# A change to a kernel

A Trainium2 kernel in Tile for eight cores. Each change is traced through the code before it is run; then its result is given, and at the end why.

## The inputs

From the reference program:

~~~python
kernel_name = 'mk_vit_tower_cls_d1_tok_img768_r4_cfebbf'
~~~

The reference program's inputs, by name, type and shape, before any split over the cores:

~~~text
x: bfloat16 [64, 3, 96, 96]
cls_tok: bfloat16 [1, 1, 192]
L0_tok_W: bfloat16 [192, 768]
L0_tok_b: bfloat16 [192]
L0_attn_W_Q: bfloat16 [12, 192, 64]
L0_attn_b_Q: bfloat16 [12, 64]
L0_attn_W_K: bfloat16 [12, 192, 64]
L0_attn_b_K: bfloat16 [12, 64]
L0_attn_W_V: bfloat16 [12, 192, 64]
L0_attn_b_V: bfloat16 [12, 64]
L0_attn_W_O: bfloat16 [12, 64, 192]
L0_attn_b_O: bfloat16 [192]
L0_ffn_gate_w: bfloat16 [192, 8]
L0_ffn_gate_b: bfloat16 [8]
L0_ffn_w1: bfloat16 [8, 192, 768]
L0_ffn_b1: bfloat16 [8, 768]
L0_ffn_w2: bfloat16 [8, 768, 192]
L0_ffn_b2: bfloat16 [8, 192]
~~~

## The kernel

This version passes the check below.

~~~python
import numpy as np
import ml_dtypes
import concourse.bass as bass
import concourse.tile as tile
from concourse import mybir
from concourse.libnrt import PhysicalAddress, logical_to_physical_core_id
from concourse.kernels.custom_comms.operand import get_peer_info
F32 = mybir.dt.float32
BF16 = mybir.dt.bfloat16
ACT = mybir.ActivationFunctionType
ALU = mybir.AluOpType
AX = mybir.AxisListType
ET = mybir.EngineType
NB = 8
S = 37
NT = NB * S
HT = NT // 2
M = HT // 2
D = 192
DP = 96
NH = 12
HP = 6
FF = 768
NE = 8
EPS = 1e-5
def input_shard_spec():
    return {"x": (("core_a", "core_b", "hbm"), None, None, None)}
C_ID, C_NID, C_MASK, C_TRI, C_W = 0, 128, 256, 320, 360
R_INC, R_IOTA, R_SEL, R_W = 0, M, M + 64, M + 64 + 512
CAP = 64
def _constants():
    c = np.zeros((128, C_W), np.float32)
    c[:, C_ID:C_ID + 128] = np.eye(128)
    c[:, C_NID:C_NID + 128] = -np.eye(128)
    for h in range(2):
        for q in range(S):
            r = 64 * h + q
            c[r, C_MASK + q] = -800.0
            c[r, C_TRI:C_TRI + S] = 1000.0 * (np.arange(S) > q)
    return c.astype(ml_dtypes.bfloat16)
def _route_constants():
    c = np.zeros((128, R_W), np.float32)
    c[:, R_INC:R_INC + M] = np.arange(128)[:, None] <= np.arange(M)[None, :]
    c[:, R_IOTA:R_IOTA + CAP] = 1 + np.arange(CAP)
    for g in range(4):
        for h in range(2):
            c[8 + 2 * g + h, R_SEL + 128 * g + 64 * h:R_SEL + 128 * g + 64 * h + 64] = 1.0
    return c.astype(ml_dtypes.bfloat16)
def _indicator():
    c = np.zeros((2, NB, S), np.float32)
    c[0, :, 1:] = 1.0
    c[1, :, 0] = 1.0
    return c.reshape(2, NT).astype(ml_dtypes.bfloat16)
def kernel(tc, ins, outs):
    nc = tc.nc
    ins = {k: v[tuple(slice(None) for _ in v.shape)] for k, v in ins.items()}
    out = outs[0][:, :, :]
    consts = nc.inline_tensor(_constants())
    rconsts = nc.inline_tensor(_route_constants())
    slotno = nc.inline_tensor((1.0 + np.arange(128) % CAP).astype(np.float32).reshape(128, 1))
    indic = nc.inline_tensor(_indicator())
    nc.scalar.preload_act_table_set("natural_log_exp_and_others")
    with tc.sbuf_pool(name="w", bufs=1) as wp, tc.sbuf_pool(name="t", bufs=3) as tp, tc.sbuf_pool(name="g", bufs=16) as gp, \
            tc.psum_pool(name="ps", bufs=3) as pp, tc.psum_pool(name="sm", bufs=1) as pp1, tc.psum_pool(name="ps2", bufs=2) as pp2:
        def ps(shape, dt=F32):
            return pp.tile(shape, dt, name="bank")
        def ps1(shape, dt=F32):
            return pp1.tile(shape, dt, name="small")
        warm = wp.tile([128, 512], BF16, name="warm")
        nc.vector.memset(warm[:], 0.0)
        eps = wp.tile([128, 1], F32, name="eps")
        nc.vector.memset(eps[:], EPS)
        half = wp.tile([128, 2], F32, name="half")
        nc.gpsimd.memset(half[:], -0.5)
        ones = wp.tile([128, 128], BF16, name="ones")
        nc.gpsimd.memset(ones[:], 1.0)
        wqkv = [wp.tile([128, NH, 2, 64], BF16, name="w" + nm) for nm in "QKV"]
        xT = [wp.tile([128, 2, HT + 32], BF16, name=f"xT{q}") for q in range(2)]
        nc.gpsimd.memset(wqkv[0][DP:128], 0.0)
        for q in range(2):
            nc.gpsimd.memset(xT[q][0:DP, :, HT:HT + 32], 0.0)
            nc.gpsimd.memset(xT[q][DP:128], 0.0)
            nc.gpsimd.memset(xT[q][DP:DP + 1, 0, 0:HT], 1.0)
        xr = [wp.tile([72, 16, 6, 16], BF16, name=f"x0{q}") for q in range(2)]
        def load_pixels(q):
            nc.sync.dma_start(out=xr[q][:].rearrange("p k j w -> p (k j w)"),
                              in_=ins["x"][4 * q:4 * q + 4].rearrange("b c (i k) w -> (b c i) (k w)", k=16))
        cst = wp.tile([128, C_W], BF16, name="cst")
        ident = cst[:, C_ID:C_ID + 128]
        wt = [wp.tile([128, FF], BF16, name="wt0"), wp.tile([64, FF], BF16, name="wt1")]
        ind = wp.tile([128, NT], BF16, name="ind")
        tb = wp.tile([128, D], BF16, name="tb")
        nc.vector.memset(tb[:], 0.0)
        nc.vector.memset(ind[:], 0.0)
        nc.vector.memset(wqkv[1][DP:128], 0.0)
        nc.vector.memset(wqkv[2][DP:128], 0.0)
        load_pixels(0)
        nc.scalar.dma_start(out=cst[:], in_=consts[:, :])
        nc.sync.dma_start(out=wt[0][:], in_=ins["L0_tok_W"][0:128, :])
        nc.scalar.dma_start(out=wt[1][:], in_=ins["L0_tok_W"][128:192, :])
        nc.sync.dma_start(out=tb[0:1], in_=ins["L0_tok_b"].rearrange("(a d) -> a d", a=1))
        nc.scalar.dma_start(out=tb[1:2], in_=ins["cls_tok"][0])
        nc.scalar.dma_start(out=ind[0:2, :], in_=indic[:, :])
        load_pixels(1)
        for w, nm in zip(wqkv, "QKV"):
            nc.sync.dma_start(out=w[0:DP].rearrange("p h j e -> p h (j e)"),
                              in_=ins["L0_attn_W_" + nm].rearrange("h (p j) e -> p h (j e)", j=2))
            nc.gpsimd.dma_start(out=w[DP:DP + 1, :, 0, :], in_=ins["L0_attn_b_" + nm].rearrange("(a h) e -> a h e", a=1))
        bO = wp.tile([128, D], BF16, name="bO")
        nc.gpsimd.dma_start(out=bO[:], in_=ins["L0_attn_b_O"].rearrange("(a d) -> a d", a=1).broadcast_to([128, D]))
        wO = wp.tile([128, HP, D], BF16, name="wO")
        nc.sync.dma_start(out=wO[:], in_=ins["L0_attn_W_O"].rearrange("(g h) e d -> (h e) g d", h=2))
        gw = wp.tile([DP + 1, 2, NE], BF16, name="gw")
        nc.gpsimd.dma_start(out=gw[0:DP], in_=ins["L0_ffn_gate_w"].rearrange("(p j) e -> p j e", j=2))
        nc.gpsimd.dma_start(out=gw[DP:DP + 1, 0, :], in_=ins["L0_ffn_gate_b"].rearrange("(a e) -> a e", a=1))
        b2 = wp.tile([128, D], BF16, name="b2")
        nc.gpsimd.memset(b2[:], 0.0)
        nc.gpsimd.dma_start(out=b2[0:NE, :], in_=ins["L0_ffn_b2"])
        w1 = wp.tile([DP + 1, NE, 2, FF], BF16, name="w1")
        w2 = wp.tile([128, NE, 6, D], BF16, name="w2")
        nc.gpsimd.dma_start(out=w1[DP:DP + 1, :, 0, :], in_=ins["L0_ffn_b1"].rearrange("(a e) h -> a e h", a=1))
        rc = wp.tile([128, R_W], BF16, name="rc")
        nc.sync.dma_start(out=rc[:], in_=rconsts[:, :])
        slot = wp.tile([128, 1], F32, name="slot")
        nc.gpsimd.dma_start(out=slot[:], in_=slotno[:, :])
        for e in range(NE):
            nc.sync.dma_start(out=w1[0:DP, e], in_=ins["L0_ffn_w1"][e].rearrange("(p j) h -> p j h", j=2))
            nc.sync.dma_start(out=w2[:, e], in_=ins["L0_ffn_w2"][e].rearrange("(k p) d -> p k d", p=128))
        XT = wp.tile([128, 2, 3, NB, S], BF16, name="XT")
        nc.vector.memset(XT[:, :, :, :, 0:1], 0.0)
        uT = [wp.tile([DP + 1, 2, HT], BF16, name=f"uT{q}") for q in range(2)]
        for q in range(2):
            nc.gpsimd.memset(uT[q][DP:DP + 1, 0, :], 1.0)
        Xe = [wp.tile([DP + 1, 2, NE * CAP], BF16, name=f"Xe{q}") for q in range(2)]
        for t in Xe:
            nc.gpsimd.memset(t[DP:DP + 1, 0, :], 1.0)
        Ps = [wp.tile([128, HP, 2, 64], BF16, name=f"P{i}") for i in range(4)]
        for P in Ps:
            nc.gpsimd.memset(P[:], 0.0)
        tie = wp.tile([128, 2, NE], F32, name="tie")
        for e in range(NE):
            nc.gpsimd.memset(tie[:, :, e:e + 1], -1e-6 * e)
        gpad = [wp.tile([128, 2, 128], BF16, name=f"gpad{i}") for i in range(2)]
        for g in gpad:
            nc.gpsimd.memset(g[:], 0.0)
        pw = ps([128, 512])
        for _ in range(7):
            nc.tensor.matmul(pw[:], lhsT=warm[:, 0:128], rhs=warm[:], start=True, stop=True, skip_group_check=True)
        wT = wp.tile([128, 6, D], BF16, name="wT")
        def weights_T(k):
            p = ps([128, 2, D], BF16)
            for kk in range(2):
                for i, (h0, hn) in enumerate([(0, 128), (128, 64)]):
                    nc.tensor.transpose(p[:, kk, h0:h0 + hn], wt[i][:, 128 * (k + kk):128 * (k + kk) + 128], ident[0:hn, 0:hn])
            nc.scalar.copy(out=wT[:, k:k + 2, :], in_=p[:])
        def pixels(q):
            x1 = wp.tile([72, 6, 16, 16], BF16, name=f"x1{q}")
            nc.vector.tensor_copy(out=x1[:].rearrange("p j k w -> p k j w"), in_=xr[q][:])
            x1v = x1[:].rearrange("p j k w -> p j (k w)")
            for hf in range(2):
                p = ps([128, 6, 4, 3, 6], BF16)
                for j in range(6):
                    nc.tensor.transpose(p[:, j].rearrange("p b c i -> p (b c i)"), x1v[:, j, 128 * hf:128 * hf + 128], ident[0:72, 0:72])
                for c in range(3):
                    dst = XT[:, hf, c, 4 * q:4 * q + 4, 1:S].rearrange("p b (i j) -> p b i j", j=6)
                    src = p[:, :, :, c, :].rearrange("p j b i -> p b i j")
                    if c == 1:
                        nc.vector.tensor_copy(out=dst, in_=src)
                    else:
                        nc.scalar.copy(out=dst, in_=src)
        def cols(q, a):
            return slice(HT * q + a, HT * q + HT, 2)
        def layernorm(srcs, nm, pool=False):
            mv = tp.tile([128, 2, 2], F32, name="mv")
            for a in range(2):
                st = tp.tile([128, 6], F32, name="st")
                nc.vector.bn_stats(out=st[0:M], in_=srcs[a])
                nc.vector.bn_aggr(out=mv[0:M, a], in_=st[0:M])
            rs = tp.tile([128, 2, 2], F32, name="rs")
            if pool:
                nc.gpsimd.tensor_scalar(out=rs[0:M, 0], in0=mv[0:M, :, 1], scalar1=EPS, scalar2=None, op0=ALU.add)
                nc.gpsimd.tensor_tensor(out=rs[0:M, 1], in0=rs[0:M, 0], in1=half[0:M], op=ALU.pow)
            else:
                nc.scalar.activation(out=rs[0:M, 0], in_=mv[0:M, :, 1], func=ACT.Ln, bias=eps[0:M])
                nc.scalar.activation(out=rs[0:M, 1], in_=rs[0:M, 0], func=ACT.Exp, scale=-0.5)
            nm1 = tp.tile([128, 1], F32, name="nm1")
            nc.vector.scalar_tensor_tensor(out=nm1[0:M], in0=mv[0:M, 1, 0:1], scalar=-1.0, in1=rs[0:M, 1, 1:2], op0=ALU.mult, op1=ALU.mult)
            ys = [tp.tile([128, D], BF16, name=f"{nm}{a}") for a in range(2)]
            nc.scalar.activation(out=ys[1][0:M], in_=srcs[1], func=ACT.Identity, scale=rs[0:M, 1, 1:2], bias=nm1[0:M])
            nc.vector.tensor_scalar(out=ys[0][0:M], in0=srcs[0], scalar1=mv[0:M, 0, 0:1], scalar2=rs[0:M, 1, 0:1],
                                    op0=ALU.subtract, op1=ALU.mult)
            return ys
        def to_columns(ys, dst, eng):
            p = ps1([DP, 2, 2, M], BF16)
            for a in range(2):
                yv = ys[a][0:M].rearrange("t (p j) -> t j p", j=2)
                for j in range(2):
                    nc.tensor.transpose(p[:, j, a, :], yv[:, j], ident[0:M, 0:M])
            eng(out=dst[0:DP, :, 0:HT].rearrange("p j (m a) -> p j m a", a=2),
                in_=p[:].rearrange("p j a m -> p j m a"))
        h0 = [None] * 2
        def embed(q):
            p = ps([128, 2, D])
            for a in range(2):
                for k in range(6):
                    nc.tensor.matmul(p[0:M, a], lhsT=XT[:, k % 2, k // 2].rearrange("p b s -> p (b s)")[:, cols(q, a)],
                                     rhs=wT[:, k, :], start=k == 0, stop=False)
                nc.tensor.matmul(p[0:M, a], lhsT=ind[:, cols(q, a)], rhs=tb[:], start=False, stop=True)
            ys = layernorm([p[0:M, a] for a in range(2)], "y")
            h0[q] = wp.tile([128, 2, D], F32, name=f"h0_{q}")
            nc.vector.tensor_add(out=h0[q][0:M], in0=p[0:M], in1=bO[0:M].unsqueeze(1).to_broadcast([M, 2, D]))
            return ys
        qk = wp.tile([128, 2 * HP, NT], BF16, name="qk")
        V = wp.tile([128, NB, HP, 64], BF16, name="V")
        def evac(dve, out, in_):
            if dve:
                nc.vector.tensor_copy(out=out, in_=in_)
            else:
                nc.scalar.copy(out=out, in_=in_)
        def proj_qk(q, s):
            p = ps([128, 3, HT])
            for i in range(3):
                g, kind = divmod(s + i, 2)
                for j in range(2):
                    for hp in range(2):
                        nc.tensor.matmul(p[64 * hp:64 * hp + 64, i], lhsT=wqkv[kind][:, 2 * g + hp, j, :],
                                         rhs=xT[q][:, j, 0:HT], start=j == 0, stop=j == 1, skip_group_check=True)
            evac(q == 0 and s % 2, qk[:, s:s + 3, HT * q:HT * q + HT], p[:])
        def proj_v(b):
            p = ps([128, HP, 64])
            for j in range(2):
                wv = wqkv[2][:, :, j, :].rearrange("p (g h) e -> p h g e", h=2)
                for hp in range(2):
                    nc.tensor.matmul(p[64 * hp:64 * hp + 64], lhsT=xT[b // 4][:, j, S * (b % 4):S * (b % 4) + 64], rhs=wv[:, hp],
                                     start=j == 0, stop=j == 1, skip_group_check=True)
            evac(False, V[:, b], p[:])
        zT = wp.tile([128, HP, NT], BF16, name="zT")
        def sl(pr, i):
            return slice(74 * pr + S * i, 74 * pr + S * i + S)
        def scores(pr):
            sc = pp2.tile([128, 2, 512], F32, name="two")
            scv = sc[:, :, 0:HP * S].rearrange("p h (g k) -> p h g k", k=S)
            for hp in range(2):
                r0 = 64 * hp
                for i in range(2):
                    nc.tensor.matmul(scv[64 * i:64 * i + 64, hp], lhsT=cst[r0:r0 + S, C_MASK:C_MASK + 64],
                                     rhs=cst[r0:r0 + S, C_TRI:C_TRI + S].unsqueeze(1).to_broadcast([S, HP, S]),
                                     start=True, stop=False, skip_group_check=True)
            for g in range(HP):
                for hp in range(2):
                    r0 = 64 * hp
                    for i in range(2):
                        nc.tensor.matmul(scv[64 * i:64 * i + S, hp, g, :], lhsT=qk[r0:r0 + 64, 2 * g, sl(pr, i)],
                                         rhs=qk[r0:r0 + 64, 2 * g + 1, sl(pr, i)], start=False, stop=False, skip_group_check=True)
            mx = tp.tile([128, 2, HP], BF16, name="mx")
            with nc.allow_low_precision(reason="row max rounded to bf16"):
                nc.vector.tensor_reduce(out=mx[:], in_=scv, axis=AX.X, op=ALU.max)
            return scv, mx
        def softmax(pr, scv, mx):
            for hp in range(2):
                nc.tensor.matmul(scv[:, hp], lhsT=cst[:, C_NID:C_NID + 128], rhs=mx[:, hp].unsqueeze(2).to_broadcast([128, HP, S]),
                                 start=False, stop=True, skip_group_check=True)
            P = Ps[pr]
            Pv = P[:, :, :, 0:S].rearrange("p g h k -> p h g k")
            ex = nc.scalar.activation(out=Pv, in_=scv, func=ACT.Exp, scale=0.125)
            sm = tp.tile([128, 2, HP], F32, name="sm")
            nc.vector.tensor_reduce(out=sm[:], in_=Pv, axis=AX.X, op=ALU.add)
            rb = tp.tile([128, 2, HP], BF16, name="rb")
            with nc.allow_low_precision(reason="softmax weights are bf16"):
                nc.vector.reciprocal(out=rb[:], in_=sm[:])
            nc.vector.tensor_tensor(out=Pv, in0=Pv, in1=rb[:].unsqueeze(3).to_broadcast([128, 2, HP, S]), op=ALU.mult)
            return ex
        def turn(pr):
            P = Ps[pr]
            pt = ps([128, HP, 128], BF16)
            for g in range(HP):
                nc.tensor.transpose(pt[:, g, :], P[:, g].rearrange("p h k -> p (h k)"), ident)
            pT = tp.tile([128, HP, 2, S], BF16, name="pT")
            nc.scalar.copy(out=pT[:], in_=pt[:].rearrange("p g (i q) -> p g i q", i=2)[:, :, :, 0:S])
            return pT
        def values(pr, pT):
            z = [ps([128, HP, 2, S]) for _ in range(2)]
            for g in range(HP):
                for i in range(2):
                    for hp in range(2):
                        r0 = 64 * hp
                        nc.tensor.matmul(z[hp][r0:r0 + 64, g, i, :], lhsT=V[r0:r0 + S, 2 * pr + i, g, :],
                                         rhs=pT[r0:r0 + S, g, i, :], start=True, stop=True, skip_group_check=True)
            zd = zT[:, :, 74 * pr:74 * pr + 74].rearrange("p g (i q) -> p g i q", i=2)
            nc.vector.tensor_copy(out=zd[0:64], in_=z[0][0:64])
            nc.scalar.copy(out=zd[64:128], in_=z[1][64:128])
        h1 = [None] * 2
        def attn_out(q):
            p = ps([128, 2, D])
            for a in range(2):
                for g in range(HP):
                    nc.tensor.matmul(p[0:M, a], lhsT=zT[:, g, cols(q, a)], rhs=wO[:, g, :], start=g == 0, stop=g == HP - 1)
            h = wp.tile([128, 2, D], F32, name=f"h1_{q}")
            nc.vector.tensor_add(out=h[0:M], in0=p[0:M], in1=h0[q][0:M])
            h1[q] = h
            return layernorm([h[0:M, a] for a in range(2)], "u", pool=q == 1)
        lgs = [None] * 2
        def logits(q, us):
            to_columns(us, uT[q], nc.vector.tensor_copy)
            p = ps1([128, 2, NE])
            for a in range(2):
                for j in range(2):
                    r = DP + 1 - j
                    nc.tensor.matmul(p[0:M, a], lhsT=uT[q][0:r, j, a:HT:2], rhs=gw[0:r, j, :], start=j == 0, stop=j == 1)
            lg = tp.tile([128, 2, NE], F32, name="lg")
            nc.vector.tensor_add(out=lg[0:M], in0=p[0:M], in1=tie[0:M])
            top = tp.tile([128, 2, 8], F32, name="top")
            for a in range(2):
                nc.vector.max(out=top[0:M, a], in_=lg[0:M, a])
            sel = tp.tile([128, 2, NE], BF16, name="sel")
            nc.vector.tensor_tensor(out=sel[0:M], in0=lg[0:M], in1=top[0:M, :, 1:2].to_broadcast([M, 2, NE]), op=ALU.is_ge)
            lgs[q] = (lg, top, sel)
        G = [[wp.tile([128, NE, CAP], BF16, name=f"G{q}{a}") for a in range(2)] for q in range(2)]
        def positions(q):
            lg, top, sel = lgs[q]
            p = ps1([128, 2, NE])
            nc.tensor.matmul(p[0:M, 0], lhsT=rc[0:M, R_INC:R_INC + M], rhs=sel[0:M, 0], start=True, stop=True)
            nc.tensor.matmul(p[0:M, 1], lhsT=ones[0:M, 0:M], rhs=sel[0:M, 0], start=True, stop=False)
            nc.tensor.matmul(p[0:M, 1], lhsT=rc[0:M, R_INC:R_INC + M], rhs=sel[0:M, 1], start=False, stop=True)
            pos = gpad[q][0:M, :, NE:2 * NE]
            nc.vector.tensor_mul(out=pos, in0=p[0:M], in1=sel[0:M])
            for a in range(2):
                nc.vector.tensor_tensor(out=G[q][a][0:M], in0=rc[0:M, R_IOTA:R_IOTA + CAP].unsqueeze(1).to_broadcast([M, NE, CAP]),
                                        in1=gpad[q][0:M, a, NE:2 * NE].unsqueeze(2).to_broadcast([M, NE, CAP]), op=ALU.is_equal)
        def gather(q, us):
            for j in range(2):
                p = ps([128, NE * CAP])
                for a in range(2):
                    nc.tensor.matmul(p[0:DP], lhsT=us[a][0:M].rearrange("t (p j) -> t j p", j=2)[:, j],
                                     rhs=G[q][a][0:M].rearrange("t e s -> t (e s)"), start=a == 0, stop=a == 1)
                evac(j, Xe[q][0:DP, j], p[0:DP])
        def gate_values(q):
            lg, top, sel = lgs[q]
            t = tp.tile([128, 2, 1], F32, name="th")
            if q == 0:
                e2 = tp.tile([128, 2, 1], F32, name="e2")
                nc.vector.tensor_sub(out=e2[0:M], in0=top[0:M, :, 1:2], in1=top[0:M, :, 0:1])
                nc.scalar.activation(out=e2[0:M], in_=e2[0:M], func=ACT.Exp)
                d1 = tp.tile([128, 2, 1], F32, name="d1")
                nc.vector.tensor_scalar(out=d1[0:M], in0=e2[0:M], scalar1=1.0, scalar2=None, op0=ALU.add)
                nc.vector.reciprocal(out=d1[0:M], in_=d1[0:M])
                nc.vector.tensor_scalar(out=t[0:M], in0=d1[0:M], scalar1=2.0, scalar2=1.0, op0=ALU.mult, op1=ALU.subtract)
            else:
                nc.vector.tensor_sub(out=t[0:M], in0=top[0:M, :, 0:1], in1=top[0:M, :, 1:2])
                nc.scalar.activation(out=t[0:M], in_=t[0:M], func=ACT.Tanh, scale=0.5)
            g2 = tp.tile([128, 2, 1], F32, name="g2")
            nc.vector.tensor_scalar(out=g2[0:M], in0=t[0:M], scalar1=-0.5, scalar2=0.5, op0=ALU.mult, op1=ALU.add)
            s1 = tp.tile([128, 2, NE], F32, name="s1")
            nc.vector.tensor_tensor(out=s1[0:M], in0=lg[0:M], in1=top[0:M, :, 0:1].to_broadcast([M, 2, NE]), op=ALU.is_ge)
            nc.vector.tensor_mul(out=s1[0:M], in0=s1[0:M], in1=t[0:M].to_broadcast([M, 2, NE]))
            s2 = tp.tile([128, 2, NE], F32, name="s2")
            nc.vector.tensor_mul(out=s2[0:M], in0=sel[0:M], in1=g2[0:M].to_broadcast([M, 2, NE]))
            nc.vector.tensor_add(out=gpad[q][0:M, :, 0:NE], in0=s1[0:M], in1=s2[0:M])
        def scatter_weights(q):
            p = ps1([128, 2, M], BF16)
            for a in range(2):
                nc.tensor.transpose(p[:, a], gpad[q][0:M, a], ident[0:M, 0:M])
            gT = tp.tile([128, 2, M], BF16, name="gT")
            nc.vector.tensor_copy(out=gT[:], in_=p[:])
            pg = ps1([128, 4, NE])
            for g in range(4):
                for a in range(2):
                    nc.tensor.matmul(pg[:, g], lhsT=G[q][a][0:M, 2 * g:2 * g + 2].rearrange("t e s -> t (e s)"),
                                     rhs=gpad[q][0:M, a, 0:NE], start=a == 0, stop=a == 1)
            gs = tp.tile([128, 4], F32, name="gs")
            pgf = pg[:].rearrange("p g e -> p (g e)")
            for h in range(2):
                nc.vector.tensor_copy(out=gs[64 * h:64 * h + 64], in_=pgf[64 * h:64 * h + 64, h::10])
            GT = tp.tile([128, 4, HT], BF16, name="GT")
            for g2 in range(2):
                p = ps([128, 2, HT])
                for g in range(2):
                    c0 = R_SEL + 128 * (2 * g2 + g)
                    nc.tensor.matmul(p[:, g], lhsT=rc[:, c0:c0 + 128], rhs=gT[:].rearrange("p a m -> p (a m)"),
                                     start=True, stop=True, skip_group_check=True)
                nc.vector.tensor_scalar(out=GT[:, 2 * g2:2 * g2 + 2], in0=p[:], scalar1=slot[:, 0:1], scalar2=None, op0=ALU.is_equal)
            return gT, gs, GT
        def up(q, e):
            p = ps([128, 6, CAP])
            for k in range(6):
                for j in range(2):
                    nc.tensor.matmul(p[:, k], lhsT=w1[0:DP + 1 - j, e, j, 128 * k:128 * k + 128], rhs=Xe[q][0:DP + 1 - j, j, CAP * e:CAP * e + CAP],
                                     start=j == 0, stop=j == 1, skip_group_check=True)
            gl = gp.tile([128, 6, CAP], BF16, name="gl")
            nc.scalar.activation(out=gl[:], in_=p[:], func=ACT.Gelu)
            return gl
        def down(q, g, gl, gs, Y):
            p = ps([128, D])
            for k in range(6):
                for h in range(2):
                    nc.tensor.matmul(p[64 * h:64 * h + 64], lhsT=gl[2 * g + h][:, k, :], rhs=w2[:, 2 * g + h, k, :],
                                     start=k == 0, stop=k == 5, skip_group_check=True)
            if g % 2:
                nc.scalar.mul(out=Y[:, g], in_=p[:], mul=gs[:, g:g + 1])
            else:
                nc.vector.tensor_scalar(out=Y[:, g], in0=p[:], scalar1=gs[:, g:g + 1], scalar2=None, op0=ALU.mult)
        res = wp.tile([128, 2, 2, D], BF16, name="res")
        def combine(q, gT, GT, Y):
            p = ps([128, 2, D])
            for a in range(2):
                nc.tensor.matmul(p[0:M, a], lhsT=gT[:, a], rhs=b2[:], start=True, stop=False)
                for g in range(4):
                    nc.tensor.matmul(p[0:M, a], lhsT=GT[:, g, M * a:M * a + M], rhs=Y[:, g], start=False, stop=g == 3)
            nc.vector.tensor_add(out=res[0:M, q], in0=p[0:M], in1=h1[q][0:M])
        pixels(0)
        for k in range(0, 6, 2):
            weights_T(k)
        ya = embed(0)
        pixels(1)
        to_columns(ya, xT[0], nc.vector.tensor_copy)
        yb = embed(1)
        for s in range(0, 12, 3):
            proj_qk(0, s)
        s0 = scores(0)
        s1 = scores(1)
        to_columns(yb, xT[1], nc.vector.tensor_copy)
        for b in range(4):
            proj_v(b)
        softmax(0, *s0)
        softmax(1, *s1)
        for s in range(0, 12, 3):
            proj_qk(1, s)
        s2 = scores(2)
        s3 = scores(3)
        t0 = turn(0)
        values(0, t0)
        t1 = turn(1)
        values(1, t1)
        for b in range(4, 8):
            proj_v(b)
        ua = attn_out(0)
        softmax(2, *s2)
        last = softmax(3, *s3)
        t2 = turn(2)
        values(2, t2)
        logits(0, ua)
        t3 = turn(3)
        values(3, t3)
        positions(0)
        gather(0, ua)
        gate_values(0)
        wa = scatter_weights(0)
        ub = attn_out(1)
        with tc.issue_after(last.ins):
            gla = [up(0, e) for e in range(4)]
            logits(1, ub)
            gla += [up(0, e) for e in range(4, 6)]
            positions(1)
            gla += [up(0, e) for e in range(6, 8)]
        Ya = wp.tile([128, 4, D], BF16, name="Ya")
        for g in range(4):
            down(0, g, gla, wa[1], Ya)
        combine(0, wa[0], wa[2], Ya)
        gather(1, ub)
        gate_values(1)
        wb = scatter_weights(1)
        glb = [up(1, e) for e in range(8)]
        Yb = wp.tile([128, 4, D], BF16, name="Yb")
        for g in range(4):
            down(1, g, glb, wb[1], Yb)
        combine(1, wb[0], wb[2], Yb)
        recv = [wp.tile([128, 8, 2, D], BF16, name=f"recv{q}") for q in range(2)]
        with tc.collective(replica_groups=[list(range(8))], shared_outs=[r[:] for r in recv], sems=2) as cc:
            for arm in tc.SwitchCoreId([ET.Pool, ET.SP], n=128):
                rank = arm.logical % 8
                base = arm.logical - rank
                if rank:
                    dst = next(PhysicalAddress.from_rid_pnc(arm.pa.rid, q) for q in range(8)
                               if PhysicalAddress.from_rid_pnc(arm.pa.rid, q).to_logical() == base)
                    info = get_peer_info(arm.pa, dst)
                    for q in range(2):
                        cc.remote_dma(recv[q][0:M, rank], res[0:M, q], remote_sem=cc.sems[q], pid=dst.pnc,
                                      routing_id=dst.rid, dma_engine_mask=info.peer_dma_mask)
                else:
                    total = 0
                    for q in range(8):
                        src = PhysicalAddress.from_rid_pnc(arm.pa.rid, q)
                        if src.phys != arm.pa.phys:
                            total += get_peer_info(src, arm.pa).peer_dma_mask.bit_count()
                    cc.wait_entry_barrier(synchronizes=[r[:] for r in recv])
                    ov = out.rearrange("(r q b) s d -> q r (b s d)", r=8, q=2).rearrange("q r (m x) -> m q r x", m=M)
                    for q in range(2):
                        nc.sync.dma_start(out=ov[:, q, 0], in_=res[0:M, q].rearrange("m a d -> m (a d)"))
                        cc.wait_inc(cc.sems[q], total, acquire=[recv[q][:]])
                        for r0, r1 in ((1, 4), (4, 8)):
                            nc.sync.dma_start(out=ov[:, q, r0:r1], in_=recv[q][0:M, r0:r1].rearrange("m r a d -> m r (a d)"))
~~~

## The check

Each version is built for the chip and then run in the instruction-level simulator with its race detector on. The run must end, and the outputs must be finite and agree with the reference within bounds. A version can fail by a data race, a semaphore race, a deadlock, NaN or inf, wrong values, a read of memory that it has not written, or a refusal by the build. The simulator fills memory that was never written with NaN and refuses most reads of bytes that still belong to an earlier tile. Tile gives a tile its slot at its first write; tiles of one tag take their slots in the order in which the code first writes them, while other ready work may be reordered; a deadlock over slots is found when the kernel is built.

## Change 1, to the kernel above

~~~diff
--- before.py
+++ after.py
@@ -7,6 +7,7 @@
 from concourse.kernels.custom_comms.operand import get_peer_info
 F32 = mybir.dt.float32
 BF16 = mybir.dt.bfloat16
+I32 = mybir.dt.int32
 ACT = mybir.ActivationFunctionType
 ALU = mybir.AluOpType
 AX = mybir.AxisListType
@@ -60,7 +61,7 @@
     slotno = nc.inline_tensor((1.0 + np.arange(128) % CAP).astype(np.float32).reshape(128, 1))
     indic = nc.inline_tensor(_indicator())
     nc.scalar.preload_act_table_set("natural_log_exp_and_others")
-    with tc.sbuf_pool(name="w", bufs=1) as wp, tc.sbuf_pool(name="t", bufs=3) as tp, tc.sbuf_pool(name="g", bufs=16) as gp, \
+    with tc.sbuf_pool(name="w", bufs=1) as wp, tc.sbuf_pool(name="t", bufs=3) as tp, tc.sbuf_pool(name="g", bufs=8) as gp, \
             tc.psum_pool(name="ps", bufs=3) as pp, tc.psum_pool(name="sm", bufs=1) as pp1, tc.psum_pool(name="ps2", bufs=2) as pp2:
         def ps(shape, dt=F32):
             return pp.tile(shape, dt, name="bank")
@@ -76,11 +77,9 @@
         nc.gpsimd.memset(ones[:], 1.0)
         wqkv = [wp.tile([128, NH, 2, 64], BF16, name="w" + nm) for nm in "QKV"]
         xT = [wp.tile([128, 2, HT + 32], BF16, name=f"xT{q}") for q in range(2)]
-        nc.gpsimd.memset(wqkv[0][DP:128], 0.0)
-        for q in range(2):
-            nc.gpsimd.memset(xT[q][0:DP, :, HT:HT + 32], 0.0)
-            nc.gpsimd.memset(xT[q][DP:128], 0.0)
-            nc.gpsimd.memset(xT[q][DP:DP + 1, 0, 0:HT], 1.0)
+        nc.gpsimd.memset(wqkv[2][DP:128], 0.0)
+        for w, nm in zip(wqkv, "QKV"):
+            nc.gpsimd.dma_start(out=w[DP:DP + 1, :, 0, :], in_=ins["L0_attn_b_" + nm].rearrange("(a h) e -> a h e", a=1))
         xr = [wp.tile([72, 16, 6, 16], BF16, name=f"x0{q}") for q in range(2)]
         def load_pixels(q):
             nc.sync.dma_start(out=xr[q][:].rearrange("p k j w -> p (k j w)"),
@@ -92,8 +91,8 @@
         tb = wp.tile([128, D], BF16, name="tb")
         nc.vector.memset(tb[:], 0.0)
         nc.vector.memset(ind[:], 0.0)
+        nc.vector.memset(wqkv[0][DP:128], 0.0)
         nc.vector.memset(wqkv[1][DP:128], 0.0)
-        nc.vector.memset(wqkv[2][DP:128], 0.0)
         load_pixels(0)
         nc.scalar.dma_start(out=cst[:], in_=consts[:, :])
         nc.sync.dma_start(out=wt[0][:], in_=ins["L0_tok_W"][0:128, :])
@@ -105,12 +104,13 @@
         for w, nm in zip(wqkv, "QKV"):
             nc.sync.dma_start(out=w[0:DP].rearrange("p h j e -> p h (j e)"),
                               in_=ins["L0_attn_W_" + nm].rearrange("h (p j) e -> p h (j e)", j=2))
-            nc.gpsimd.dma_start(out=w[DP:DP + 1, :, 0, :], in_=ins["L0_attn_b_" + nm].rearrange("(a h) e -> a h e", a=1))
         bO = wp.tile([128, D], BF16, name="bO")
         nc.gpsimd.dma_start(out=bO[:], in_=ins["L0_attn_b_O"].rearrange("(a d) -> a d", a=1).broadcast_to([128, D]))
         wO = wp.tile([128, HP, D], BF16, name="wO")
         nc.sync.dma_start(out=wO[:], in_=ins["L0_attn_W_O"].rearrange("(g h) e d -> (h e) g d", h=2))
         gw = wp.tile([DP + 1, 2, NE], BF16, name="gw")
+        for e in range(NE):
+            nc.gpsimd.memset(gw[DP:DP + 1, 1, e:e + 1], -1e-6 * e)
         nc.gpsimd.dma_start(out=gw[0:DP], in_=ins["L0_ffn_gate_w"].rearrange("(p j) e -> p j e", j=2))
         nc.gpsimd.dma_start(out=gw[DP:DP + 1, 0, :], in_=ins["L0_ffn_gate_b"].rearrange("(a e) -> a e", a=1))
         b2 = wp.tile([128, D], BF16, name="b2")
@@ -130,16 +130,13 @@
         nc.vector.memset(XT[:, :, :, :, 0:1], 0.0)
         uT = [wp.tile([DP + 1, 2, HT], BF16, name=f"uT{q}") for q in range(2)]
         for q in range(2):
-            nc.gpsimd.memset(uT[q][DP:DP + 1, 0, :], 1.0)
+            nc.gpsimd.memset(uT[q][DP:DP + 1], 1.0)
         Xe = [wp.tile([DP + 1, 2, NE * CAP], BF16, name=f"Xe{q}") for q in range(2)]
         for t in Xe:
             nc.gpsimd.memset(t[DP:DP + 1, 0, :], 1.0)
         Ps = [wp.tile([128, HP, 2, 64], BF16, name=f"P{i}") for i in range(4)]
         for P in Ps:
             nc.gpsimd.memset(P[:], 0.0)
-        tie = wp.tile([128, 2, NE], F32, name="tie")
-        for e in range(NE):
-            nc.gpsimd.memset(tie[:, :, e:e + 1], -1e-6 * e)
         gpad = [wp.tile([128, 2, 128], BF16, name=f"gpad{i}") for i in range(2)]
         for g in gpad:
             nc.gpsimd.memset(g[:], 0.0)
@@ -152,10 +149,11 @@
             for kk in range(2):
                 for i, (h0, hn) in enumerate([(0, 128), (128, 64)]):
                     nc.tensor.transpose(p[:, kk, h0:h0 + hn], wt[i][:, 128 * (k + kk):128 * (k + kk) + 128], ident[0:hn, 0:hn])
-            nc.scalar.copy(out=wT[:, k:k + 2, :], in_=p[:])
+            evac(k == 0, wT[:, k:k + 2, :], p[:])
         def pixels(q):
             x1 = wp.tile([72, 6, 16, 16], BF16, name=f"x1{q}")
-            nc.vector.tensor_copy(out=x1[:].rearrange("p j k w -> p k j w"), in_=xr[q][:])
+            eng = nc.gpsimd if q else nc.vector
+            eng.tensor_copy(out=x1[:].rearrange("p j k w -> p k j w"), in_=xr[q][:])
             x1v = x1[:].rearrange("p j k w -> p j (k w)")
             for hf in range(2):
                 p = ps([128, 6, 4, 3, 6], BF16)
@@ -200,7 +198,7 @@
                 in_=p[:].rearrange("p j a m -> p j m a"))
         h0 = [None] * 2
         def embed(q):
-            p = ps([128, 2, D])
+            p = pp2.tile([128, 2, 512], F32, name="two")[:, :, 0:D]
             for a in range(2):
                 for k in range(6):
                     nc.tensor.matmul(p[0:M, a], lhsT=XT[:, k % 2, k // 2].rearrange("p b s -> p (b s)")[:, cols(q, a)],
@@ -268,7 +266,8 @@
             rb = tp.tile([128, 2, HP], BF16, name="rb")
             with nc.allow_low_precision(reason="softmax weights are bf16"):
                 nc.vector.reciprocal(out=rb[:], in_=sm[:])
-            nc.vector.tensor_tensor(out=Pv, in0=Pv, in1=rb[:].unsqueeze(3).to_broadcast([128, 2, HP, S]), op=ALU.mult)
+            eng = nc.vector if pr % 2 else nc.gpsimd
+            eng.tensor_tensor(out=Pv, in0=Pv, in1=rb[:].unsqueeze(3).to_broadcast([128, 2, HP, S]), op=ALU.mult)
             return ex
         def turn(pr):
             P = Ps[pr]
@@ -305,19 +304,18 @@
             p = ps1([128, 2, NE])
             for a in range(2):
                 for j in range(2):
-                    r = DP + 1 - j
-                    nc.tensor.matmul(p[0:M, a], lhsT=uT[q][0:r, j, a:HT:2], rhs=gw[0:r, j, :], start=j == 0, stop=j == 1)
-            lg = tp.tile([128, 2, NE], F32, name="lg")
-            nc.vector.tensor_add(out=lg[0:M], in0=p[0:M], in1=tie[0:M])
+                    nc.tensor.matmul(p[0:M, a], lhsT=uT[q][:, j, a:HT:2], rhs=gw[:, j, :], start=j == 0, stop=j == 1)
             top = tp.tile([128, 2, 8], F32, name="top")
             for a in range(2):
-                nc.vector.max(out=top[0:M, a], in_=lg[0:M, a])
+                nc.vector.max(out=top[0:M, a], in_=p[0:M, a])
             sel = tp.tile([128, 2, NE], BF16, name="sel")
-            nc.vector.tensor_tensor(out=sel[0:M], in0=lg[0:M], in1=top[0:M, :, 1:2].to_broadcast([M, 2, NE]), op=ALU.is_ge)
-            lgs[q] = (lg, top, sel)
+            nc.vector.tensor_tensor(out=sel[0:M], in0=p[0:M], in1=top[0:M, :, 1:2].to_broadcast([M, 2, NE]), op=ALU.is_ge)
+            s1 = tp.tile([128, 2, NE], F32, name="s1")
+            nc.vector.tensor_tensor(out=s1[0:M], in0=p[0:M], in1=top[0:M, :, 0:1].to_broadcast([M, 2, NE]), op=ALU.is_ge)
+            lgs[q] = (s1, top, sel)
         G = [[wp.tile([128, NE, CAP], BF16, name=f"G{q}{a}") for a in range(2)] for q in range(2)]
         def positions(q):
-            lg, top, sel = lgs[q]
+            sel = lgs[q][2]
             p = ps1([128, 2, NE])
             nc.tensor.matmul(p[0:M, 0], lhsT=rc[0:M, R_INC:R_INC + M], rhs=sel[0:M, 0], start=True, stop=True)
             nc.tensor.matmul(p[0:M, 1], lhsT=ones[0:M, 0:M], rhs=sel[0:M, 0], start=True, stop=False)
@@ -335,7 +333,7 @@
                                      rhs=G[q][a][0:M].rearrange("t e s -> t (e s)"), start=a == 0, stop=a == 1)
                 evac(j, Xe[q][0:DP, j], p[0:DP])
         def gate_values(q):
-            lg, top, sel = lgs[q]
+            s1, top, sel = lgs[q]
             t = tp.tile([128, 2, 1], F32, name="th")
             if q == 0:
                 e2 = tp.tile([128, 2, 1], F32, name="e2")
@@ -350,8 +348,6 @@
                 nc.scalar.activation(out=t[0:M], in_=t[0:M], func=ACT.Tanh, scale=0.5)
             g2 = tp.tile([128, 2, 1], F32, name="g2")
             nc.vector.tensor_scalar(out=g2[0:M], in0=t[0:M], scalar1=-0.5, scalar2=0.5, op0=ALU.mult, op1=ALU.add)
-            s1 = tp.tile([128, 2, NE], F32, name="s1")
-            nc.vector.tensor_tensor(out=s1[0:M], in0=lg[0:M], in1=top[0:M, :, 0:1].to_broadcast([M, 2, NE]), op=ALU.is_ge)
             nc.vector.tensor_mul(out=s1[0:M], in0=s1[0:M], in1=t[0:M].to_broadcast([M, 2, NE]))
             s2 = tp.tile([128, 2, NE], F32, name="s2")
             nc.vector.tensor_mul(out=s2[0:M], in0=sel[0:M], in1=g2[0:M].to_broadcast([M, 2, NE]))
@@ -380,25 +376,56 @@
                                      start=True, stop=True, skip_group_check=True)
                 nc.vector.tensor_scalar(out=GT[:, 2 * g2:2 * g2 + 2], in0=p[:], scalar1=slot[:, 0:1], scalar2=None, op0=ALU.is_equal)
             return gT, gs, GT
-        def up(q, e):
-            p = ps([128, 6, CAP])
-            for k in range(6):
-                for j in range(2):
-                    nc.tensor.matmul(p[:, k], lhsT=w1[0:DP + 1 - j, e, j, 128 * k:128 * k + 128], rhs=Xe[q][0:DP + 1 - j, j, CAP * e:CAP * e + CAP],
-                                     start=j == 0, stop=j == 1, skip_group_check=True)
-            gl = gp.tile([128, 6, CAP], BF16, name="gl")
-            nc.scalar.activation(out=gl[:], in_=p[:], func=ACT.Gelu)
+        def up(q, g):
+            p = pp2.tile([128, 2, 512], F32, name="two")[:, :, 0:6 * CAP].rearrange("p h (k s) -> p h k s", s=CAP)
+            for h in range(2):
+                e = 2 * g + h
+                for k in range(6):
+                    for j in range(2):
+                        r = DP + 1 - j
+                        nc.tensor.matmul(p[:, h, k], lhsT=w1[0:r, e, j, 128 * k:128 * k + 128], rhs=Xe[q][0:r, j, CAP * e:CAP * e + CAP],
+                                         start=j == 0, stop=j == 1, skip_group_check=True)
+            gl = gp.tile([128, 2, 6, CAP], BF16, name="gl")
+            nc.scalar.activation(out=gl[:], in_=p, func=ACT.Gelu)
             return gl
         def down(q, g, gl, gs, Y):
             p = ps([128, D])
             for k in range(6):
                 for h in range(2):
-                    nc.tensor.matmul(p[64 * h:64 * h + 64], lhsT=gl[2 * g + h][:, k, :], rhs=w2[:, 2 * g + h, k, :],
+                    nc.tensor.matmul(p[64 * h:64 * h + 64], lhsT=gl[g][:, h, k, :], rhs=w2[:, 2 * g + h, k, :],
                                      start=k == 0, stop=k == 5, skip_group_check=True)
-            if g % 2:
-                nc.scalar.mul(out=Y[:, g], in_=p[:], mul=gs[:, g:g + 1])
-            else:
-                nc.vector.tensor_scalar(out=Y[:, g], in0=p[:], scalar1=gs[:, g:g + 1], scalar2=None, op0=ALU.mult)
+            nc.vector.tensor_scalar(out=Y[:, g], in0=p[:], scalar1=gs[:, g:g + 1], scalar2=None, op0=ALU.mult)
+        def overflows():
+            p = ps1([128, 2, NE])
+            for q in range(2):
+                for a in range(2):
+                    nc.tensor.matmul(p[0:32, q], lhsT=ones[0:M, 0:32], rhs=lgs[q][2][0:M, a], start=a == 0, stop=a == 1)
+            cnt = wp.tile([1, 1], I32, name="cnt")
+            with nc.allow_low_precision(reason="counts are small integers"):
+                nc.vector.tensor_reduce(out=cnt[:], in_=p[0:1], axis=AX.XY, op=ALU.max)
+            return nc.values_load(cnt[0:1, 0:1], min_val=0, max_val=HT)
+        def beyond():
+            gv = [wp.tile([128, 2, NE], F32, name=f"gv{q}") for q in range(2)]
+            for q in range(2):
+                nc.vector.scalar_tensor_tensor(out=gv[q][0:M], in0=gpad[q][0:M, :, NE:2 * NE], scalar=float(CAP),
+                                               in1=gpad[q][0:M, :, 0:NE], op0=ALU.is_gt, op1=ALU.mult)
+            with tc.For_i(0, NE, 1) as e:
+                for q in range(2):
+                    glo = gp.tile([128, 6, HT], BF16, name="glo")
+                    p = pp2.tile([128, 2, 512], F32, name="two")[:, :, 0:3 * HT].rearrange("p h (k t) -> p h k t", t=HT)
+                    for k in range(6):
+                        for j in range(2):
+                            r = DP + 1 - j
+                            nc.tensor.matmul(p[:, k // 3, k % 3], lhsT=w1[0:r, bass.ds(e, 1), j, 128 * k:128 * k + 128].rearrange("p o h -> p (o h)"),
+                                             rhs=uT[q][0:r, j, :], start=j == 0, stop=j == 1, skip_group_check=True)
+                    nc.scalar.activation(out=glo[:].rearrange("p (h k) t -> p h k t", h=2), in_=p, func=ACT.Gelu)
+                    p = ps([128, 2, D])
+                    for a in range(2):
+                        for k in range(6):
+                            nc.tensor.matmul(p[0:M, a], lhsT=glo[:, k, a:HT:2], rhs=w2[:, bass.ds(e, 1), k, :].rearrange("p o d -> p (o d)"),
+                                             start=k == 0, stop=k == 5)
+                        nc.vector.scalar_tensor_tensor(out=h1[q][0:M, a], in0=p[0:M, a], scalar=gv[q][0:M, a, bass.ds(e, 1)],
+                                                       in1=h1[q][0:M, a], op0=ALU.mult, op1=ALU.add)
         res = wp.tile([128, 2, 2, D], BF16, name="res")
         def combine(q, gT, GT, Y):
             p = ps([128, 2, D])
@@ -411,31 +438,34 @@
         for k in range(0, 6, 2):
             weights_T(k)
         ya = embed(0)
+        to_columns(ya, xT[0], nc.vector.tensor_copy)
         pixels(1)
-        to_columns(ya, xT[0], nc.vector.tensor_copy)
         yb = embed(1)
         for s in range(0, 12, 3):
             proj_qk(0, s)
         s0 = scores(0)
+        to_columns(yb, xT[1], nc.vector.tensor_copy)
         s1 = scores(1)
-        to_columns(yb, xT[1], nc.vector.tensor_copy)
-        for b in range(4):
+        proj_qk(1, 0)
+        softmax(0, *s0)
+        proj_qk(1, 3)
+        softmax(1, *s1)
+        proj_qk(1, 6)
+        proj_v(0)
+        proj_qk(1, 9)
+        s2 = scores(2)
+        for b in range(1, 4):
             proj_v(b)
-        softmax(0, *s0)
-        softmax(1, *s1)
-        for s in range(0, 12, 3):
-            proj_qk(1, s)
-        s2 = scores(2)
         s3 = scores(3)
         t0 = turn(0)
         values(0, t0)
         t1 = turn(1)
+        softmax(2, *s2)
         values(1, t1)
+        last = softmax(3, *s3)
+        ua = attn_out(0)
         for b in range(4, 8):
             proj_v(b)
-        ua = attn_out(0)
-        softmax(2, *s2)
-        last = softmax(3, *s3)
         t2 = turn(2)
         values(2, t2)
         logits(0, ua)
@@ -443,23 +473,26 @@
         values(3, t3)
         positions(0)
         gather(0, ua)
+        ub = attn_out(1)
         gate_values(0)
         wa = scatter_weights(0)
-        ub = attn_out(1)
         with tc.issue_after(last.ins):
-            gla = [up(0, e) for e in range(4)]
+            gla = [up(0, 0)]
             logits(1, ub)
-            gla += [up(0, e) for e in range(4, 6)]
+            gla += [up(0, 1)]
             positions(1)
-            gla += [up(0, e) for e in range(6, 8)]
+            gla += [up(0, g) for g in range(2, 4)]
+        gate_values(1)
+        big = overflows()
+        gather(1, ub)
+        with tc.If(big > CAP):
+            beyond()
+        wb = scatter_weights(1)
         Ya = wp.tile([128, 4, D], BF16, name="Ya")
         for g in range(4):
             down(0, g, gla, wa[1], Ya)
         combine(0, wa[0], wa[2], Ya)
-        gather(1, ub)
-        gate_values(1)
-        wb = scatter_weights(1)
-        glb = [up(1, e) for e in range(8)]
+        glb = [up(1, g) for g in range(4)]
         Yb = wp.tile([128, 4, D], BF16, name="Yb")
         for g in range(4):
             down(1, g, glb, wb[1], Yb)
~~~

### Trace

1. The hunks in order.
 - `I32` is added.
 - Pool `g` drops from 16 to 8 bufs (tags `gl`, later `glo`).
 - At the `xT` line, five lines of gpsimd memsets leave (`wqkv[0]` rows 96-127 and three memsets of each `xT[q]`). A memset of `wqkv[2][DP:128]` and the three bias DMAs come in.
 - The vector memset of `wqkv[2]` becomes one of `wqkv[0]`, beside the one of `wqkv[1]`.
 - The bias DMAs leave the weight loop, and `gw[96, 1, :]` gets the tie constants.
 - `uT` row 96 becomes 1.0 in both j, and `tie` goes.
 - `weights_T` uses `evac`; `pixels(1)` copies on gpsimd.
 - `embed` takes tag `two`.
 - `softmax` multiplies on gpsimd for even `pr`.
 - `logits` reads PSUM directly and makes `s1`; `positions` and `gate_values` follow.
 - `up` handles two experts in a `two` tile, and `down` indexes `gl[g][:, h, k]`.
 - `overflows` and `beyond` are new.
 - The main sequence is reordered, with a `tc.If` before `scatter_weights(1)`.

2. PSUM space. Tag `bank` has 3 slots of one bank, `small` 1 slot of one bank, `two` 2 slots of [128, 2, 512] fp32 = 4096 bytes = 2 banks each. The sum is 3 + 1 + 4 = 8 banks, unchanged. In `up` each h half holds 6*64 = 384 fp32 within its 512. In `beyond` each half holds 3*148 = 444. In `embed` each a has 192 columns in its own bank. No output crosses a bank.

3. Does tag `two` deadlock? The first writes run embed(0), embed(1), scores(0), scores(1), scores(2), scores(3), then `up`. embed(0)'s tile is last read by its layernorm and the `h0` add, so scores(0) can have its slot. scores(2) needs scores(0)'s slot, and `softmax(0, *s0)` is written before it. scores(3) needs slot 1, and `softmax(1, *s1)` precedes it. The first `up` needs softmax(2), which also precedes. No cycle appears.

4. SBUF space. The `g` pool was 16*768 = 12288 bytes. It is now 8*1536 + 8*1792 = 26624 bytes, with `glo`'s 1776 padded to 1792. The large `w` tiles are w1 24576, w2 18432, recv 12288, wqkv 9216, qk 7104, and V, Ps, xr and x1 at about 6144 each. Everything together stays well below the roughly 208 KiB that the Trainium skill's SBUF page gives as usable. Space closes.

5. New operands on gpsimd. `eng.tensor_tensor(out=Pv, in0=Pv, ...)` and the `pixels(1)` copy touch only SBUF, so the skill's rule that GpSimd cannot reach PSUM is kept. In `logits`, the max and both `is_ge` take one PSUM input `p` and one SBUF input `top`, which fits the one-PSUM-input rule for VectorE.

6. `weights_T` calls `evac`, defined further down. Is the name bound? The first call of `weights_T` is in the main sequence after `def evac`, so the closure resolves.

7. `logits` now contracts 97 rows for both j. `uT[q][DP:DP + 1]` is 1.0 in full and `gw[96, 1, e]` is -1e-6*e, with `gw[96, 0]` from the gate bias DMA. Rows 0..95 come from the DMA and `to_columns`. All bytes are written, and the tie term is still added. `s1` and `sel` keep at most two live tiles in three slots.

8. `down` reads `gl[g][:, h, k, :]` against `w2[:, 2 * g + h]`, and `up(q, g)` computes `e = 2 * g + h`. For g = 0 these are experts 0 and 1, for g = 3 experts 6 and 7. The pairing agrees. `gla` has four members.

9. `overflows` writes `p[0:32, q]` for q = 0 and 1 as separate groups, each ended before the next opens. The reduce reads `p[0:1]`, which is written. `beyond` updates `h1` before either `combine` adds it. `gv` reads `gpad` after `gate_values(1)` and `positions(1)`. The internals of `values_load` are not printed.

10. Weight bias rows. The sequence in the code is now: memset `wqkv[2][96:128]` to 0, DMA of biases Q, K, V into row 96 of j = 0, then `nc.vector.memset(wqkv[0][DP:128], 0.0)` and the same for `wqkv[1]`. Is the order a race? Tile orders the overlapping writes in code order, so the memset waits for the DMA. The result is that the Q and K bias rows are zeroed after being loaded; only V's bias survives. No later line reloads them. With nonzero biases this is a value fault, ordered but wrong.

11. `xT` rows 96..127. Who writes them now? The removed lines were `memset(xT[q][DP:128], 0.0)` and `memset(xT[q][DP:DP + 1, 0, 0:HT], 1.0)`. Every remaining line naming `xT` is: its allocation, `to_columns(ya, xT[0], ...)`, `to_columns(yb, xT[1], ...)`, and the reads in `proj_qk` and `proj_v`. `to_columns` writes `dst[0:DP, :, 0:HT]`, i.e. partitions 0..95, columns 0..147. No added line of the diff restores a memset under this name.

12. The first reader: `proj_qk(0, 0)`, i = 0, j = 0, hp = 0 uses `lhsT=wqkv[0][:, 0, 0, :]` and `rhs=xT[0][:, 0, 0:HT]`, all 128 partitions. Rows 96..127 of the moving operand were never written. Do the zero weight rows save it? Rows 97..127 of `wqkv` are zero, but unwritten memory holds NaN and zero times NaN is NaN; the read itself also covers never-written bytes. Row 96 was meant to carry the 1.0 that multiplies the bias.

13. The column padding has the same gap. `proj_v(3)` reads columns 111..174 of `xT[0]`; columns 148..174 are unwritten even on partitions 0..95, since `memset(xT[q][0:DP, :, HT:HT + 32], 0.0)` is gone. `proj_v(7)` repeats this for `xT[1]`.

14. Could earlier work fail first? Ahead of `proj_qk(0, 0)` stand the warm-up matmuls, the pixel transposes, `weights_T` and `embed`, whose operands (`warm`, `x1`, `wt`, `XT`, `ind`, `tb`) are all written. The `XT` class column is zeroed and the rest filled by `pixels`. None of these is at fault.

15. Weighing. The unwritten `xT` rows are read on every schedule and on every core, at the first projection, well before any output exists. The overwritten Q and K biases come second, as a value fault that would show only at the end. A build refusal around `values_load` or the dynamic loop is possible but no printed line shows one. The forecast is a read of never-written memory in `proj_qk(0, 0)`, which would otherwise appear as NaN downstream.

Verdict before the run: it reads memory that it has not written, or goes out of bounds (chance of passing: 3 in 100).

### Result

The version read memory that it had not written, or went out of bounds.

~~~text
concourse.bass_interp.WorkerFailure: Worker process crashed during simulation: 1 (exit code 1), 2 (exit code 1), 3 (exit code 1), 4 (exit code 1), 5 (exit code 1), 6 (exit code 1), 7 (exit code 1), 8 (exit code 1)
Worker 1 raised RuntimeError: Attempt to read data for sbuf tensor xT0_128 (id: 13) accessed memory that's partially uninitialized
(The other workers' errors are in this exception's `raised`, and on stderr.)
~~~

## Trying a fix

Steps 11 to 13 found this: worker 1's `xT0_128` is `xT[0]`, and its "partially uninitialized" bytes are the rows or padding whose memsets left. Those three memsets must return for both halves. Step 10's slip also needs mending: zeroing must precede the bias DMAs.

~~~diff
--- before.py
+++ after.py
@@ -78,5 +78,11 @@
         wqkv = [wp.tile([128, NH, 2, 64], BF16, name="w" + nm) for nm in "QKV"]
         xT = [wp.tile([128, 2, HT + 32], BF16, name=f"xT{q}") for q in range(2)]
+        nc.vector.memset(wqkv[0][DP:128], 0.0)
+        nc.vector.memset(wqkv[1][DP:128], 0.0)
         nc.gpsimd.memset(wqkv[2][DP:128], 0.0)
+        for q in range(2):
+            nc.gpsimd.memset(xT[q][0:DP, :, HT:HT + 32], 0.0)
+            nc.gpsimd.memset(xT[q][DP:128], 0.0)
+            nc.gpsimd.memset(xT[q][DP:DP + 1, 0, 0:HT], 1.0)
         for w, nm in zip(wqkv, "QKV"):
             nc.gpsimd.dma_start(out=w[DP:DP + 1, :, 0, :], in_=ins["L0_attn_b_" + nm].rearrange("(a h) e -> a h e", a=1))
@@ -92,6 +98,4 @@
         nc.vector.memset(tb[:], 0.0)
         nc.vector.memset(ind[:], 0.0)
-        nc.vector.memset(wqkv[0][DP:128], 0.0)
-        nc.vector.memset(wqkv[1][DP:128], 0.0)
         load_pixels(0)
         nc.scalar.dma_start(out=cst[:], in_=consts[:, :])
~~~

With the three memsets and `to_columns`, every byte of both `xT` tiles is written before the projections, and row 96 supplies the bias factor. All three bias rows are now loaded after zeroing. No tile or slot is added. The remaining risk is the new `values_load`, `tc.If` and dynamic loop, which the first fault may have hidden; the printed operands there appear fully written, so a pass is likely. Chance of passing: 83 in 100.

The patched version passed the check.

The pass bears out the `xT` repair. Restoring the writes cures the fault rather than quieting the check. It was not run on a chip. The bias reorder was not run alone, so it is not proven.

## Why change 1 failed

The rule comes from the check: a matmul's read of bytes never written is refused, even where the weight rows are zero. Before the change the deleted memsets protected these lines, since `to_columns` stores only to `dst[0:DP, :, 0:HT]`.

By the code, a chip would be harmed too: the V bias in `wqkv[2]` row 96 would be multiplied by leftover bytes, giving wrong V for a nonzero bias (not run). The missing padding columns alone would spoil only V rows past the 37 that `values` reads. Rows 97 to 127 meet zero weights and matter only if the leftover bytes are NaN or inf.

The trace in hindsight. The forecast before the first run was right. Step 11 decided it by listing the remaining lines that name `xT`, and step 12 found the likely first read. Step 5 is false in "the max and both `is_ge` take one PSUM input `p` and one SBUF input `top`": `nc.vector.max` has the single input `p`, and `top` is its output; the legality finding stands. Step 4 calls the total "well below" the limit without adding it up. Step 9 leaves `values_load` open; the message of change 1 comes from the simulation, so the build had already accepted that version with `values_load`, `tc.If` and the dynamic loop in it. Step 10's second fault is real in the code, but no run shows it by itself: the first fault hid it, and the patched version mends it in the same run as the first, by zeroing `wqkv[0]` and `wqkv[1]` before their bias DMAs.

To carry over. When a change removes or moves memsets of padding or of a ones row, list every remaining writer of that tile with its partition and column range, and compare it with the full range that each later instruction reads; also check that a moved memset still comes before the DMA into the same rows.
